# A change to a kernel

A Trainium2 kernel in raw Bass. Each change is traced through the code before it is run; then its result is given, and at the end why.

## The inputs

The reference program's inputs, by name, type and shape:

~~~text
L0_attn_x: float32 [8, 256, 128]
L0_attn_gamma: float32 [128]
L0_attn_beta: float32 [128]
L0_attn_w_qkv: float32 [384, 128]
L0_ffn_wq: float32 [128, 128]
L0_ffn_wk: float32 [32, 128]
L0_ffn_wv: float32 [32, 128]
L0_ffn_wo: float32 [128, 128]
L0_ffn_q_gain: float32 [16]
L0_ffn_k_gain: float32 [4]
L0_ffn_fc_s1: float32 [8, 128, 64]
L0_ffn_fc_s2: float32 [8, 512, 64]
L0_ffn_fc_mix: float32 [8, 512, 128]
L0_ffn_fc_logits: float32 [8]
L0_ffn_pj_s1: float32 [8, 512, 64]
L0_ffn_pj_s2: float32 [8, 128, 64]
L0_ffn_pj_mix: float32 [8, 128, 512]
L0_ffn_pj_logits: float32 [8]
~~~

## The kernel

This version passes the check below. Parts that the changes do not touch are left out, as marked.

~~~python
from contextlib import ExitStack
import concourse.bass as bass
from concourse import mybir
F32 = mybir.dt.float32
BF16 = mybir.dt.bfloat16
U32 = mybir.dt.uint32
ALU = mybir.AluOpType
ACT = mybir.ActivationFunctionType
AX_X = mybir.AxisListType.X
P = 128
BATCH, SEQ, E = 8, 256, 128
HEADS, KV_HEADS, D = 16, 4, 8
GROUPS, QUADS = 4, 4
STRIP = 32
STRIPS = SEQ // STRIP
STREAMS = 4
TURNS = BATCH // STREAMS
TILES = SEQ // P
NHT = TILES * (HEADS + KV_HEADS)
ROWS = 3 * STRIP
MROWS = ROWS + QUADS
HID, BLK, BANK, TOPK = 512, 64, 8, 2
NB_IN = {"fc": E // BLK, "pj": HID // BLK}
SCALE = float(D) ** -0.5
LN_EPS, RMS_EPS = 1e-5, 1e-6
CONSTS = {}
# ... lines 27 to 31 left out
CONST_COLS = _at
def score_units():
    units = []
    for s in (7, 6, 5, 4):
        units += [[(s, 0, 2, 0)], [(s, 2, 2, 0)]]
    units += [[(3, 0, 4, 0)], [(2, 0, 4, 0)], [(1, 0, 4, 0), (0, 0, 4, 256)]]
    return units
def prob_units():
    units = []
    for a, b in ((0, None), (1, 7), (2, 6), (3, 5)):
        for g in (0, 2):
            unit = [(a, g, 2, 0)]
            if b is not None:
                unit.append((b, g, 2, 2 * (SEQ - STRIP * a)))
            units.append(unit)
    units.append([(4, 0, 4, 0)])
    return units
S_UNITS, P_UNITS = score_units(), prob_units()
NS, NP = len(S_UNITS), len(P_UNITS)
S_RING, T_RING, P_RING = 3, 2, 4
BLOCK_TICKS = 14
CORES = 2 * STREAMS
T_START = 3
UNIT_AT = {0: 0, 1: 1, 2: 2, 4: 3, 5: 4, 7: 5, 8: 6, 10: 7, 11: 8}
PRODUCT_AT = {3: 0, 6: 1, 9: 2, 12: 3, 13: 4}
T_TICKS = 14
S_USES = NS + 1
_SPLIT = [(0, "act", "high"), (1, "dve", "resid"), (1, "sp", "rows_high"), (2, "act", "mid"), (3, "sp", "rows_mid"),
          (3, "dve", "low"), (4, "sp", "rows_low"), (7, "dve", "bd_q"), (8, "dve", "bd_k0"),
          (9, "act", "bd_k1_0"), (10, "act", "bd_k1_1"), (11, "act", "bd_k1_2"), (12, "act", "bd_k1_3")]
CHAINS = {
    "load": [(0, "sp", "load")],
    "front": [(0, "dve", "ln_stats"), (0, "pool", "ln_root"), (1, "dve", "ln_out"), (2, "pe", "tr"),
              (3, "dve", "xt"), (3, "pe", "proj"), (6, "pe", "proj_v"), (7, "act", "vbd")]
             + [(4 + t, e, s) for t, e, s in _SPLIT],
    "middle": [(0, "pe", "perm"), (1, "dve", "residual"), (1, "dve", "ln_stats"), (1, "pool", "ln_root"), (2, "dve", "ln_out"),
               (2, "act", "squares"), (3, "dve", "rms_var"), (3, "pool", "rms_root"), (4, "dve", "rms_hat"), (5, "pe", "tr"),
               (6, "act", "xt"), (6, "pe", "proj_tok"), (7, "act", "tok_copy"), (7, "pe", "proj_v"), (8, "act", "vbd"),
# ... lines 70 to 72 left out
    "end": [(0, "pe", "wo"), (1, "dve", "residual"), (1, "act", "squares"), (1, "pool", "sum2"), (2, "dve", "rms_var"),
            (2, "pool", "rms_root"), (3, "dve", "rms_hat"), (4, "pe", "tr"), (5, "act", "xt"), (5, "pe", "fc0"),
            (6, "act", "relu0"), (6, "pe", "fc1"), (7, "dve", "square0"), (7, "act", "relu1"), (8, "dve", "square1"),
            (8, "pe", "pj"), (9, "dve", "last_sum"), (9, "dve", "ln_stats"), (9, "pool", "ln_root"), (10, "dve", "ln_out"),
            (11, "sp", "store")],
    "fold": [(0, "pe", "s1_tr"), (1, "dve", "s1_copy")]
            + [(m + t, e, f"{s}{m}") for m in range(2 * TOPK) for t, e, s in ((1, "pe", "mix"), (2, "act", "copy_a"), (2, "dve", "copy_b"), (3, "sp", "roll"))]
            + [(7, "pe", "fold_fc"), (8, "sp", "negatives"), (9, "pe", "fold_pj"), (10, "dve", "fold_copy"), (10, "pe", "fold_end")],
}
BD_K1 = ("bd_k1_0", "bd_k1_1", "bd_k1_2", "bd_k1_3")
FRONT_STEPS = ("perm", "tr", "proj", "proj_v", "proj_tok", "tr_qk", "wo", "fc0", "fc1", "pj")
class Schedule:
    def __init__(self, chains, maxima, products):
        self.maxima, self.products = maxima, products
        steps = [(start + t, n, i, engine, step, (kind, q)) for n, (start, kind, q) in enumerate(chains)
                 for i, (t, engine, step) in enumerate(CHAINS[kind])]
        self.steps = sorted(steps, key=lambda s: s[:3])
        self.ticks = max([self.steps[-1][0] + 1] + [start + NS + 2 for start, _ in maxima])
        self.count, self.use, taken, used = {}, {}, {}, [0, 0]
        for _, _, _, _, step, key in self.steps:
            taken[step] = taken.get(step, 0) + 1
            self.count[step, key] = taken[step]
            if step in FRONT_STEPS:
                bank = sum(used) % 2
                used[bank] += 1
                self.use[step, key] = (bank, used[bank])
    def maxima_at(self, tick):
        return [(i, core, tick - start) for i, (start, core) in enumerate(self.maxima) if 0 <= tick - start <= NS + 1]
    def products_at(self, tick):
        return [(i, core, UNIT_AT.get(tick - start), PRODUCT_AT.get(tick - start))
                for i, (start, core) in enumerate(self.products) if 0 <= tick - start < T_TICKS]
    def at(self, tick, engine):
        return [(step, key) for t, _, _, e, step, key in self.steps if t == tick and e == engine]
PROLOGUE = Schedule([(0, "front", 0), (9, "front", 1), (8, "fold", 0)], [(18, CORES)], [])
LOOP = Schedule([(0, "front", 2), (BLOCK_TICKS - 2, "front", 3)]
                + [((q + 1) * BLOCK_TICKS + T_START + 1, "middle", q) for q in range(STREAMS)]
                + [((q + 5) * BLOCK_TICKS + T_START, "end", q) for q in range(STREAMS)]
                + [((q + 5) * BLOCK_TICKS + 5, "load", q) for q in range(STREAMS)]
                + [(5 * BLOCK_TICKS + 13, "front", 0), (6 * BLOCK_TICKS + 13, "front", 1)],
                [(n * BLOCK_TICKS, n + 1) for n in range(CORES)],
                [(n * BLOCK_TICKS + (T_START if n else 0), n) for n in range(CORES)])
def keys_of(s):
    return STRIP * (s + 1)
def queries_of(s):
    return SEQ - STRIP * s
def build(nc, io, out):
    with ExitStack() as ctx:
        def sb(name, shape, dt=F32):
            return ctx.enter_context(nc.sbuf_tensor(name, shape, dt))
        def psum(name, shape, dt=F32):
            return ctx.enter_context(nc.psum_tensor(name, shape, dt))
        def sem(name):
            return ctx.enter_context(nc.semaphore(name))
        front = psum("front", [P, 2, 512])
        score = psum("score", [P, S_RING, 512])
        score_t = psum("score_t", [P, T_RING, 512])
        pv_bank = psum("pv_bank", [P, 512])
        cst = sb("cst", [P, CONST_COLS])
        def const(name):
            return cst[:, CONSTS[name][0]:CONSTS[name][1]]
        setup_ctx = ExitStack()
        def ts(name, shape, dt=F32):
            return setup_ctx.enter_context(nc.sbuf_tensor(name, shape, dt))
# ... lines 136 to 149 left out
        minus_half = sb("minus_half", [P, NHT])
        k_bd = [[sb(f"k_bd{q}_{n}", [MROWS, GROUPS * STRIPS, P], BF16) for n in range(2)] for q in range(STREAMS)]
        v_bd = [sb(f"v_bd{q}", [P, STRIPS, GROUPS, STRIP]) for q in range(STREAMS)]
        def per_stream(name, shape, dt=F32):
            return [sb(f"{name}{q}", shape, dt) for q in first_streams]
        def streams():
            return {
                "x_hat": per_stream("x_hat", [P, TILES, E]),
                "x1": per_stream("x1_", [P, TILES, E]), "y1": per_stream("y1_", [P, TILES, E]), "x2": per_stream("x2_", [P, TILES, E]),
                "x_t": per_stream("x_t", [P, SEQ]), "y_t": per_stream("y_t", [P, SEQ]),
                "q_rows": per_stream("q_rows", [MROWS, 2, GROUPS, SEQ], BF16),
                "k_rows": per_stream("k_rows", [ROWS, GROUPS, SEQ], BF16),
                "q_bd": per_stream("q_bd", [ROWS, GROUPS * STRIPS, P], BF16),
                "bn": per_stream("bn", [P, TILES, 6]), "mv": per_stream("mv", [P, TILES, 2]),
                "var_ln": per_stream("var_ln", [P, TILES]), "rstd_ln": per_stream("rstd_ln", [P, TILES]),
                "sumsq": per_stream("sumsq", [P, TILES]), "var_rms": per_stream("var_rms", [P, TILES]),
                "rstd_rms": per_stream("rstd_rms", [P, TILES])}
        x_in = [sb(f"x_in{q}", [P, TILES, E]) for q in range(STREAMS)]
        first_streams = (0, 1)
        S = streams()
        parts = sb("parts", [P, 3, 2 * SEQ], BF16)
        qk_res = sb("qk_res", [P, 2 * SEQ])
# ... lines 172 to 196 left out
        first_streams = (2, 3)
        for name, tiles in streams().items():
            S[name] += tiles
        x_hat, x1, y1, x2, x_t, y_t = (S[n] for n in ("x_hat", "x1", "y1", "x2", "x_t", "y_t"))
        q_rows, k_rows, q_bd = (S[n] for n in ("q_rows", "k_rows", "q_bd"))
        bn, mv, var_ln, rstd_ln, sumsq, var_rms, rstd_rms = (S[n] for n in ("bn", "mv", "var_ln", "rstd_ln", "sumsq", "var_rms", "rstd_rms"))
        junk = sb("junk", [P, E])
        qk_tok, qk_sq, qk_n = (sb(n, [P, NHT * D]) for n in ("qk_tok", "qk_sq", "qk_n"))
        qk_c, qk_s = qk_tok, qk_sq
        head_ss, head_var, head_rt, head_rr, head_rg = (sb(n, [P, NHT]) for n in ("head_ss", "head_var", "head_rt", "head_rr", "head_rg"))
        rot = sb("rot", [P, 2 * SEQ])
        relu = sb("relu", [P, 2 * SEQ])
        hid_t = sb("hid_t", [P, 4, SEQ])
        probs = sb("probs", [P, P_RING, 512])
        rden = sb("rden", [P, SEQ])
        cst_in, wqkv_in, w_in, affine_in, gain_done, logit_in, bank_in = (sem(n) for n in (
            "cst_in", "wqkv_in", "w_in", "affine_in", "gain_in_done", "logit_in", "bank_in"))
        top_done, exp_done, coef_done, coefp_done, coefb_done = (sem(n) for n in ("top_done", "exp_done", "coef_done", "coefp_done", "coefb_done"))
# ... lines 215 to 217 left out
        pool_set, set_chain = sem("pool_set"), sem("set_chain")
        turn_sems = []
        def tsem(name):
            s = sem(name)
            turn_sems.append(s)
            return s
        done = {n: tsem(n + "_done") for n in (
            "ln_stats", "ln_root", "ln_out", "squares", "rms_var", "rms_root", "rms_hat", "high", "mid", "low",
            "vbd", "bd_q", "bd_k0", "bd_k1_3", "head_sums", "head_root", "head_norm", "rope_cos", "rope_sin", "rope_add",
            "sum2", "square0", "square1")}
        loaded = [tsem(f"loaded{q}") for q in range(STREAMS)]
        front_full = [tsem("front0_full"), tsem("front1_full")]
        front_read = [tsem("front0_read"), tsem("front1_read")]
        rows_q0, rows_k0, rows_p1, stored = (tsem(n) for n in ("rows_q0", "rows_k0", "rows_p1", "stored"))
        s_done, s_read, m_ready, m_in = (tsem(n) for n in ("s_done", "s_read", "m_ready", "m_in"))
        t_done, p_ready, pv_done, y_ready = (tsem(n) for n in ("t_done", "p_ready", "pv_done", "y_ready"))
        dve_order = tsem("dve_order")
        def flat(tile):
            return tile[:].rearrange("p t e -> p (t e)")
        def source(key):
            return "proj" if key[0] == "front" else "tr_qk"
        members = []
        def sync_setup(sp):
            sp.dma_start(logits[:, 0, :], io["fc_logits"].rearrange("(a b) -> a b", a=1)).then_inc(logit_in, 16)
            sp.dma_start(logits[:, 1, :], io["pj_logits"].rearrange("(a b) -> a b", a=1)).then_inc(logit_in, 16)
            sp.dma_start(cst[:], io["consts"]).then_inc(cst_in, 16)
            sp.dma_start(x_in[0][:], io["x"][0].rearrange("(t p) e -> p t e", p=P)).then_inc(loaded[0], 16)
            sp.dma_start(w_raw[:, 0:3, :], io["w_qkv"].rearrange("(s p) e -> p s e", p=P)).then_inc(wqkv_in, 16)
            sp.dma_start(gamma[:], io["gamma"].rearrange("(a b) -> a b", b=1)).then_inc(affine_in, 16)
            sp.dma_start(beta[:], io["beta"].rearrange("(a b) -> a b", b=1)).then_inc(affine_in, 16)
            sp.dma_start(w_raw[:, 3, :], io["wq"]).then_inc(w_in, 16)
            sp.dma_start(w_raw[:, 4, :], io["wo"]).then_inc(w_in, 16)
            sp.dma_start(wkv_raw[0:32, :], io["wk"]).then_inc(w_in, 16)
            sp.dma_start(wkv_raw[32:64, :], io["wv"]).then_inc(w_in, 16)
# ... lines 252 to 269 left out
            for q in range(1, STREAMS):
                sp.dma_start(x_in[q][:], io["x"][q].rearrange("(t p) e -> p t e", p=P)).then_inc(loaded[q], 16)
            sp.dma_start(gain_in[:, 0:HEADS], io["q_gain"].partition_broadcast(P)).then_inc(gain_done, 16)
            sp.dma_start(gain_in[:, HEADS:], io["k_gain"].partition_broadcast(P)).then_inc(gain_done, 16)
        def sync_negatives(sp):
            sp.wait_ge(b16_ready, 1)
            for q in range(STREAMS):
                for n in range(2):
                    src = negsel[ROWS:MROWS, :].rearrange("p (o n) -> p o n", o=1).to_broadcast([QUADS, GROUPS * STRIPS, P])
                    sp.dma_start(k_bd[q][n][ROWS:MROWS, :, :], src).then_inc(neg_in, 16)
        def pool_setup(pool):
            nc.gpsimd.memset(minus_half[:], -0.5).then_inc(pool_set, 1)
            for q in range(STREAMS):
                nc.gpsimd.memset(v_bd[q][:], 0.0).then_inc(pool_set, 1)
            pool.wait_ge(pool_set, 1 + STREAMS)
        def scalar_setup(act):
            act.wait_ge(coef_done, 1)
            nc.scalar.activation(coef_tmp[:, 1, :], coef_tmp[:, 0, :], ACT.Exp).then_inc(exp_done, 1)
            act.wait_ge(pool_set, 1 + STREAMS)
        def vector_setup(dve):
            n_chain = [0]
            def link(ins):
                n_chain[0] += 1
                ins.then_inc(set_chain, 1)
                dve.wait_ge(set_chain, n_chain[0])
            dve.wait_ge(logit_in, 32)
            for w in range(2):
                nc.vector.max(top_v[:, w, :], logits[:, w, :]).then_inc(set_chain, 1)
                n_chain[0] += 1
            dve.wait_ge(set_chain, n_chain[0])
# ... lines 300 to 304 left out
            link(nc.vector.reciprocal(coef[:, :, 0], coef_tmp[:, 2, :]))
            nc.vector.tensor_tensor(coef[:, :, 1], coef[:, :, 0], coef_tmp[:, 1, :], ALU.mult).then_inc(coef_done, 1)
            dve.wait_ge(cst_in, 16)
            nc.vector.tensor_copy(ident_b[:], const("ident"))
# ... lines 309 to 321 left out
        def vector_fold(dve, step):
            if step == "s1_copy":
                dve.wait_ge(w_tr, 1)
                nc.vector.tensor_copy(wqk_t[:, 0:P], score[:, 0, 0:128])
                nc.vector.tensor_copy(wqk_t[:, P:P + 32], score[:, 0, 128:160])
                for g in range(GROUPS):
                    nc.vector.tensor_copy(wv_t[1][:].rearrange("p (j g c) -> p j g c", j=4, g=4)[:, :, g, :],
                                          score[:, 0, 160:192].rearrange("p (j c) -> p j c", j=4))
                nc.vector.tensor_copy(wo_t[:], score[:, 0, 256:384]).then_inc(w_ready, 1)
                dve.wait_ge(coefp_done, 1)
                nc.vector.tensor_copy(coef_b[:], score[0:BLK, 2, 0:4]).then_inc(coefb_done, 1)
                dve.wait_ge(s1_tr, 1)
                for k in range(TOPK):
                    nc.vector.tensor_copy(fc_s1_t[k][:], pv_bank[0:BLK, k * P:(k + 1) * P])
                    ins = nc.vector.tensor_copy(pj_s1_t[k][:], score_t[0:BLK, k, :])
                ins.then_inc(s1_ready, 1)
                dve.wait_ge(coefb_done, 1)
            elif step == "fold_copy":
                dve.wait_ge(folded, 2)
                nc.vector.tensor_copy(w_fc[:], score_t[:, 0, :])
                nc.vector.tensor_copy(w_pj[:].rearrange("p t n -> p (t n)"), pv_bank[:]).then_inc(fold_read, 1)
                for name, full in (("cos", cos_t), ("sin", sin_t)):
                    for t in range(TILES):
                        one = const(name)[:, t * D:(t + 1) * D].rearrange("p (o c) -> p o c", o=1)
                        nc.vector.tensor_copy(full[:, t * P:(t + 1) * P].rearrange("p (h c) -> p h c", c=D),
                                              one.to_broadcast([P, HEADS, D]))
                        nc.vector.tensor_copy(full[:, SEQ + t * 32:SEQ + (t + 1) * 32].rearrange("p (h c) -> p h c", c=D),
                                              one.to_broadcast([P, KV_HEADS, D]))
                dve.wait_ge(gain_done, 32)
                for at, h, src in ((0, HEADS, gain_in[:, 0:HEADS]), (TILES * HEADS, KV_HEADS, gain_in[:, HEADS:])):
                    ins = nc.vector.tensor_copy(gain[:, at:at + TILES * h].rearrange("p (t h) -> p t h", t=TILES),
                                                src.rearrange("p (o h) -> p o h", o=1).to_broadcast([P, TILES, h]))
                ins.then_inc(fold_read, 1)
                dve.wait_ge(fold_read, 2)
            else:
                m = int(step[-1])
                dve.wait_ge(mixed, m + 1)
                if m >= 2:
                    dve.wait_ge(roll_in[m - 2], 16)
                for rep in range(2):
                    ins = nc.vector.tensor_scalar(twice_at(m, 1, rep), mixed_at(m, 1), coef_b[:, m:m + 1], None, ALU.mult)
                ins.then_inc(read_b, 1)
        def scalar_fold(act, step):
            m = int(step[-1])
            act.wait_ge(coefb_done, 1)
            act.wait_ge(mixed, m + 1)
            if m >= 2:
                act.wait_ge(roll_in[m - 2], 16)
            for rep in range(2):
                ins = nc.scalar.activation(twice_at(m, 0, rep), mixed_at(m, 0), ACT.Copy, scale=coef_b[:, m:m + 1])
            ins.then_inc(read_a, 1)
        def sync_fold(sp, step):
            if step == "negatives":
                return sync_negatives(sp)
            m = int(step[-1])
            sp.wait_ge(read_a, m + 1)
            sp.wait_ge(read_b, m + 1)
            n_in = NB_IN["fc"] if m < 2 else NB_IN["pj"]
            shift = (members[m] % n_in) * (1024 // n_in)
            both = twice[m % 2][:].rearrange("p a n -> p (a n)")
            sp.dma_start(rolled[m][:], both[:, bass.ds(shift, 1024)]).then_inc(roll_in[m], 16)
        def mix_bank(m, half):
            return (score if m % 2 == 0 else score_t)[0:BLK, half, :]
        def mixed_at(m, half):
            if m < 2:
                return mix_bank(m, half).rearrange("p (g t e) -> p g t e", g=2, t=4)
            return mix_bank(m, half).rearrange("p (g e) -> p g e", g=8)
        def twice_at(m, half, rep):
            if m < 2:
                return twice[m % 2][:, rep, :].rearrange("p (g t h e) -> p g t h e", g=2, t=4, h=2)[:, :, :, half, :]
            return twice[m % 2][:, rep, :].rearrange("p (g h e) -> p g h e", g=8, h=2)[:, :, half, :]
# ... lines 393 to 460 left out
        def sync_program(sp, plan, x_rows, o_rows):
            for tick in range(plan.ticks):
                for step, key in plan.at(tick, "sp"):
                    kind, q = key
                    n = plan.count[step, key]
                    if kind == "fold":
                        sync_fold(sp, step)
                    elif step == "load":
                        if q < 2:
                            sp.wait_ge(y_ready, STREAMS + q + 1)
                        else:
                            bank, use = plan.use["perm", ("middle", q)]
                            sp.wait_ge(front_read[bank], use)
                        sp.dma_start(x_in[q][:], x_rows[q]).then_inc(loaded[q], 16)
                    elif step == "store":
                        sp.wait_ge(done["ln_out"], plan.count["ln_out", key])
                        sp.dma_start(o_rows[q], x2[q][:]).then_inc(stored, 16)
                    else:
                        name, moves = {
                            "rows_high": ("high", ((q_rows, 0, 0, 0), (q_rows, 0, 1, 0), (k_rows, 0, 0, 0), (k_rows, 0, 2, 0))),
                            "rows_mid": ("mid", ((q_rows, 0, 2, 1), (k_rows, 0, 1, 1))),
                            "rows_low": ("low", ((k_rows, 1, 0, 0), (k_rows, 1, 1, 1), (k_rows, 1, 2, 2),
                                                 (q_rows, 1, 0, 2), (q_rows, 1, 1, 1), (q_rows, 1, 2, 0)))}[step]
                        sp.wait_ge(done[name], plan.count[name, key])
                        if step == "rows_low" and n > 1:
                            sp.wait_ge(done["bd_k1_3"], n - 1)
                        for rows, n_pass, block, part in moves:
                            signal = rows_p1 if n_pass else (rows_q0 if rows is q_rows else rows_k0)
                            at = SEQ if rows is q_rows else 0
                            if rows is q_rows:
                                dst = q_rows[q][:, n_pass]
                            else:
                                dst = k_rows_p1[:] if n_pass else k_rows[q][:]
                            sp.dma_start(dst[32 * block:32 * block + 32], parts[:, part, at:at + SEQ]).then_inc(signal, 16)
                for i, core, u in plan.maxima_at(tick):
                    if u == NS + 1:
                        sp.wait_ge(s_read, (i + 1) * S_USES)
                        for j in range(QUADS):
                            sp.dma_start(q_rows[core % STREAMS][ROWS + j:ROWS + j + 1].rearrange("p a g (s n) -> p (a g s) n", n=STRIP),
                                         mx_t[:, STRIP * j:STRIP * j + STRIP]).then_inc(m_in, 16)
            sp.wait_ge(m_in, 64 * len(plan.maxima))
            for q in range(STREAMS):
                sp.wait_ge(loaded[q], 16)
            if plan.products:
                sp.wait_ge(stored, 16 * STREAMS)
        def pool_program(pool, plan):
            for tick in range(plan.ticks):
                for step, key in plan.at(tick, "pool"):
                    kind, q = key
                    if step == "ln_root":
                        pool.wait_ge(done["ln_stats"], plan.count["ln_stats", key])
                        nc.gpsimd.tensor_tensor(rstd_ln[q][:], var_ln[q][:], minus_half[:, 0:TILES], ALU.pow).then_inc(done[step], 1)
                    elif step == "rms_root":
                        pool.wait_ge(done["rms_var"], plan.count["rms_var", key])
                        nc.gpsimd.tensor_tensor(rstd_rms[q][:], var_rms[q][:], minus_half[:, 0:TILES], ALU.pow).then_inc(done[step], 1)
                    elif step == "rope_cos":
                        pool.wait_ge(done["head_norm"], plan.count["head_norm", key])
                        nc.gpsimd.tensor_tensor(qk_c[:], qk_n[:], cos_t[:], ALU.mult).then_inc(done[step], 1)
                    elif step == "rope_add":
                        pool.wait_ge(done["rope_cos"], plan.count["rope_cos", key])
                        pool.wait_ge(done["rope_sin"], plan.count["rope_sin", key])
                        nc.gpsimd.tensor_tensor(rot[:, SEQ:].rearrange("p (a c g) -> p a g c", c=D, g=4),
                                                qk_c[:, 0:SEQ].rearrange("p (a g c) -> p a g c", g=4, c=D),
                                                qk_s[:, 0:SEQ].rearrange("p (a g c) -> p a g c", g=4, c=D), ALU.add)
                        keys = [t[:, SEQ:].rearrange("p (a o c) -> p a o c", o=1, c=D).to_broadcast([P, 2 * QUADS, GROUPS, D]) for t in (qk_c, qk_s)]
                        nc.gpsimd.tensor_tensor(rot[:, 0:SEQ].rearrange("p (a c g) -> p a g c", c=D, g=4), keys[0], keys[1], ALU.add).then_inc(done[step], 1)
                    else:
                        bank, n = plan.use["wo", key]
                        pool.wait_ge(front_read[bank], n)
                        nc.gpsimd.tensor_tensor(flat(x1[q]), flat(x2[q]), flat(y1[q]), ALU.add).then_inc(done[step], 1)
        def scalar_program(act, plan):
            for tick in range(plan.ticks):
# ... lines 533 to 602 left out
                for step, key in plan.at(tick, "act"):
                    if step in BD_K1:
# ... lines 605 to 609 left out
                        if j == QUADS - 1:
                            ins.then_inc(done[step], 1)
        def vector_program(dve, plan):
            n_order = [0]
            def link(ins):
                n_order[0] += 1
                ins.then_inc(dve_order, 1)
                dve.wait_ge(dve_order, n_order[0])
            def step_of(step, key):
                kind, q = key
                if kind == "fold":
                    vector_fold(dve, step)
                elif step == "ln_stats":
                    if kind == "front":
                        if q < 2:
                            dve.wait_ge(loaded[q], 16)
                        src = x_in[q]
                    else:
                        src = x1[q]
                    for t in range(TILES):
                        ins = nc.vector.bn_stats(bn[q][:, t, :], src[:, t, :])
                    link(ins)
                    for t in range(TILES):
                        ins = nc.vector.bn_aggr(mv[q][:, t, :], bn[q][:, t, :])
                    link(ins)
                    nc.vector.tensor_scalar(var_ln[q][:], mv[q][:, :, 1], LN_EPS, None, ALU.add).then_inc(done[step], 1)
                elif step == "ln_out":
                    src, dst = {"front": (x_in, x_hat), "middle": (x1, y1), "end": (x1, x2)}[kind]
                    dve.wait_ge(done["ln_root"], plan.count["ln_root", key])
                    for t in range(TILES):
                        ins = nc.vector.tensor_scalar(dst[q][:, t, :], src[q][:, t, :], mv[q][:, t, 0:1], rstd_ln[q][:, t:t + 1],
                                                      ALU.subtract, ALU.mult)
                    ins.then_inc(done[step], 1)
                elif step == "rms_var":
                    dve.wait_ge(done["squares"], TILES * plan.count["squares", key])
                    nc.vector.tensor_scalar(var_rms[q][:], sumsq[q][:], 1.0 / E, RMS_EPS, ALU.mult, ALU.add).then_inc(done[step], 1)
                elif step == "rms_hat":
                    dve.wait_ge(done["rms_root"], plan.count["rms_root", key])
                    src = y1[q] if kind == "middle" else x2[q]
                    for t in range(TILES):
                        ins = nc.vector.tensor_scalar(x_hat[q][:, t, :], src[:, t, :], rstd_rms[q][:, t:t + 1], None, ALU.mult)
                    ins.then_inc(done[step], 1)
                elif step == "xt":
                    bank, use = plan.use["tr", key]
                    dve.wait_ge(front_full[bank], use)
                    nc.vector.tensor_scalar(x_t[q][:], front[:, bank, 0:SEQ], gamma[:, 0:1], beta[:, 0:1], ALU.mult, ALU.add).then_inc(front_read[bank], 1)
                elif step == "residual":
                    bank, use = plan.use["perm" if kind == "middle" else "wo", key]
                    a, dst = (x_in, x1) if kind == "middle" else (y1, x2)
                    dve.wait_ge(front_full[bank], use)
                    nc.vector.tensor_tensor(flat(dst[q]), flat(a[q]), front[:, bank, 0:SEQ], ALU.add).then_inc(front_read[bank], 1)
                    dve.wait_ge(front_read[bank], use)
                elif step == "last_sum":
# ... lines 663 to 704 left out
            for tick in range(plan.ticks):
# ... lines 706 to 708 left out
                for i, core, u in plan.maxima_at(tick):
                    use = i * S_USES + min(u, NS)
                    if u < NS:
                        dve.wait_ge(s_done, use + 1)
                        for strip, g0, ng, off in S_UNITS[u]:
                            w = keys_of(strip)
                            ins = nc.vector.tensor_reduce(mx[:, g0:g0 + ng, strip],
                                                          score[:, use % S_RING, off:off + ng * w].rearrange("p (g k) -> p g k", g=ng),
                                                          AX_X, ALU.max)
                        ins.then_inc(s_read, 1)
                    elif u == NS:
                        dve.wait_ge(s_read, use)
# ... lines 721 to 723 left out
                    else:
                        dve.wait_ge(s_done, use + 1)
                        if i:
                            dve.wait_ge(m_in, 64 * i)
                        nc.vector.tensor_copy(mx_t[:], score[0:64, use % S_RING, 0:64].bitcast(BF16)).then_inc(s_read, 1)
                for i, core, _, pr in plan.products_at(tick):
                    if pr == 4:
                        dve.wait_ge(pv_done, (i + 1) * 5)
                        link(nc.vector.reciprocal(rden[:], pv_bank[:, SEQ:]))
                        nc.vector.tensor_tensor(y_t[core % STREAMS][:], pv_bank[:, 0:SEQ], rden[:], ALU.mult).then_inc(y_ready, 1)
                for step, key in plan.at(tick, "dve"):
                    if step in ("bd_q", "bd_k0"):
                        step_of(step, key)
        def tensor_program(pe, plan):
            ident = const("ident")
            def made_by(core):
                if core < 2:
                    return None
                return ("middle" if STREAMS <= core < CORES else "front", core % STREAMS)
            def scores(i, core, u):
                q, use = core % STREAMS, i * S_USES + u
                if u == 0 and made_by(core):
                    pe.wait_ge(done["bd_k0"], plan.count["bd_k0", made_by(core)])
                if use >= S_RING:
                    pe.wait_ge(s_read, use - S_RING + 1)
# ... lines 749 to 784 left out
            def product(core, pr):
# ... lines 786 to 788 left out
                if pr == 0:
                    if core:
                        pe.wait_ge(y_ready, core)
                    if made_by(core):
                        bank, use = plan.use["proj_v", made_by(core)]
# ... lines 794 to 806 left out
            def step_of(step, key):
                kind, q = key
                bank, use = plan.use[step, key]
                dst = front[:, bank, :]
                if step == "perm":
                    pe.wait_ge(y_ready, q + 1)
                elif step == "wo":
                    pe.wait_ge(y_ready, STREAMS + q + 1)
                elif step == "tr":
                    stage = "ln_out" if kind == "front" else "rms_hat"
                    pe.wait_ge(done[stage], plan.count[stage, key])
                elif step in ("proj", "proj_v", "proj_tok", "fc0", "fc1"):
                    b, u = plan.use["tr", key]
                    pe.wait_ge(front_read[b], u)
                elif step == "tr_qk":
                    pe.wait_ge(done["rope_add"], plan.count["rope_add", key])
                elif step == "pj":
                    pe.wait_ge(done["square1"], plan.count["square1", key])
                if use > 1:
                    pe.wait_ge(front_read[bank], use - 1)
                layer = 0 if kind == "front" else 1
                if step in ("perm", "tr", "wo", "pj", "proj_tok"):
                    for t in range(TILES):
                        cols = slice(t * P, (t + 1) * P)
                        if step == "perm":
                            mm = pe.transpose(dst[:, cols], y_t[q][:, cols], const("perm"))
                        elif step == "tr":
                            mm = pe.transpose(dst[:, cols], x_hat[q][:, t, :], ident)
                        elif step == "wo":
                            mm = pe.matmul(dst[:, cols], y_t[q][:, cols], wo_t[:], start=(t == 0), stop=True, skip_group_check=True)
                        elif step == "proj_tok":
                            pe.matmul(dst[:, cols], x_t[q][:, cols], wqk_t[:, 0:P], start=(t == 0), stop=True, skip_group_check=True)
                            mm = pe.matmul(dst[:, SEQ + t * 32:SEQ + (t + 1) * 32], x_t[q][:, cols], wqk_t[:, P:], start=False, stop=True, skip_group_check=True)
                        else:
                            for h in range(4):
                                mm = pe.matmul(dst[:, cols], hid_t[:, h, cols], w_pj[:, h, :], start=(t == 0 and h == 0), stop=(h == 3), skip_group_check=True)
                elif step == "proj":
                    pe.matmul(dst[:, 0:SEQ], wk_t[:], x_t[q][:], start=True, stop=True, skip_group_check=True)
                    mm = pe.matmul(dst[:, SEQ:], wq_t[:], x_t[q][:], start=False, stop=True, skip_group_check=True)
                elif step == "tr_qk":
                    for t in range(2 * TILES):
                        mm = pe.transpose(dst[:, t * P:(t + 1) * P], rot[:, t * P:(t + 1) * P], ident)
                elif step == "proj_v":
                    for s in range(STRIPS):
                        for j in range(QUADS):
                            mm = pe.matmul(dst[32 * j:32 * j + 32, s * 32:s * 32 + 32], x_t[q][:, STRIP * s:STRIP * s + STRIP],
                                           wv_t[layer][:, 32 * j:32 * j + 32], start=True, stop=True, skip_group_check=True)
                else:
                    for i in range(2):
                        h = 2 * int(step[-1]) + i
                        mm = pe.matmul(dst[:, i * SEQ:(i + 1) * SEQ], w_fc[:, h * P:(h + 1) * P], x_t[q][:], start=(i == 0), stop=True, skip_group_check=True)
                mm.then_inc(front_full[bank], 1)
# ... lines 859 to 878 left out
        def clear_turn():
            with nc.Block() as block:
                @block.sync
                def _(sp):
                    for s in turn_sems[0::5]:
                        sp.sem_clear(s)
                @block.gpsimd
                def _(pool):
                    for s in turn_sems[1::5]:
                        pool.sem_clear(s)
                @block.scalar
                def _(act):
                    for s in turn_sems[2::5]:
                        act.sem_clear(s)
                @block.vector
                def _(dve):
                    for s in turn_sems[3::5]:
                        dve.sem_clear(s)
                @block.tensor
                def _(pe):
                    for s in turn_sems[4::5]:
                        pe.sem_clear(s)
        x_flat = io["x"].rearrange("b n e -> (b n) e")
        o_flat = out.rearrange("b n e -> (b n) e")
        def rows_at(ap, at):
            return ap[bass.ds(at, SEQ)].rearrange("(t p) e -> p t e", p=P)
        with nc.Block() as block:
            @block.sync
            def _(sp):
                sync_setup(sp)
                sync_program(sp, PROLOGUE, None, None)
                sp.wait_ge(neg_in, 16 * 2 * STREAMS)
            @block.gpsimd
            def _(pool):
                pool_setup(pool)
                pool_program(pool, PROLOGUE)
            @block.scalar
            def _(act):
                scalar_setup(act)
                scalar_program(act, PROLOGUE)
            @block.vector
            def _(dve):
                vector_setup(dve)
                vector_program(dve, PROLOGUE)
            @block.tensor
            def _(pe):
                tensor_setup(pe)
                tensor_program(pe, PROLOGUE)
        clear_turn()
        with nc.Fori(0, TURNS) as turn:
            here = turn * (STREAMS * SEQ)
            after = (turn * (STREAMS * SEQ) + STREAMS * SEQ) % (BATCH * SEQ)
            x_rows = [rows_at(x_flat, after + q * SEQ) for q in range(STREAMS)]
            o_rows = [rows_at(o_flat, here + q * SEQ) for q in range(STREAMS)]
            with nc.Block() as block:
                @block.sync
                def _(sp):
                    sync_program(sp, LOOP, x_rows, o_rows)
                @block.gpsimd
                def _(pool):
                    pool_program(pool, LOOP)
                @block.scalar
                def _(act):
                    scalar_program(act, LOOP)
                @block.vector
                def _(dve):
                    vector_program(dve, LOOP)
                @block.tensor
                def _(pe):
                    tensor_program(pe, LOOP)
            clear_turn()
_INS = {"x": "L0_attn_x", "gamma": "L0_attn_gamma", "beta": "L0_attn_beta", "w_qkv": "L0_attn_w_qkv",
        "wq": "L0_ffn_wq", "wk": "L0_ffn_wk", "wv": "L0_ffn_wv", "wo": "L0_ffn_wo",
        "q_gain": "L0_ffn_q_gain", "k_gain": "L0_ffn_k_gain",
        "fc_s1": "L0_ffn_fc_s1", "fc_s2": "L0_ffn_fc_s2", "fc_mix": "L0_ffn_fc_mix", "fc_logits": "L0_ffn_fc_logits",
# ... lines 954 to 957 left out
    def part(name):
        return c[:, CONSTS[name][0]:CONSTS[name][1]]
# ... lines 960 to 977 left out
def kernel(**inputs):
# ... lines 979 to 984 left out
    for name, given in _INS.items():
        a = _np.ascontiguousarray(inputs[given])
        arrays[f"in_{name}"] = a
        io[name] = nc.dram_tensor(f"in_{name}", a.shape, _mybir.dt.from_np(a.dtype), kind="ExternalInput").ap()
    arrays["in_consts"] = _constants()
    io["consts"] = nc.dram_tensor("in_consts", (P, CONST_COLS), _mybir.dt.float32, kind="ExternalInput").ap()
    out = nc.dram_tensor("out_x", (BATCH, SEQ, E), _mybir.dt.float32, kind="ExternalOutput").ap()
# ... lines 992 to 995 left out
~~~

## The check

Each version is built for the chip and then run in the instruction-level simulator with its race detector on. The run must end, and the outputs must be finite and agree with the reference within bounds. A version can fail by a data race, a semaphore race, a deadlock, NaN or inf, wrong values, a read of memory that it has not written, or a refusal by the build. The simulator fills memory that was never written with NaN and refuses most reads of bytes that still belong to an earlier tile.

## Change 1, to the kernel above

~~~diff
--- before.py
+++ after.py
@@ -57,13 +57,13 @@
 T_TICKS = 14
 S_USES = NS + 1
 _SPLIT = [(0, "act", "high"), (1, "dve", "resid"), (1, "sp", "rows_high"), (2, "act", "mid"), (3, "sp", "rows_mid"),
-          (3, "dve", "low"), (4, "sp", "rows_low"), (7, "dve", "bd_q"), (8, "dve", "bd_k0"),
+          (3, "dve", "low"), (4, "sp", "rows_low"), (6, "dve", "bd_q"), (7, "dve", "bd_k0"),
           (9, "act", "bd_k1_0"), (10, "act", "bd_k1_1"), (11, "act", "bd_k1_2"), (12, "act", "bd_k1_3")]
 CHAINS = {
     "load": [(0, "sp", "load")],
     "front": [(0, "dve", "ln_stats"), (0, "pool", "ln_root"), (1, "dve", "ln_out"), (2, "pe", "tr"),
-              (3, "dve", "xt"), (3, "pe", "proj"), (6, "pe", "proj_v"), (7, "act", "vbd")]
-             + [(4 + t, e, s) for t, e, s in _SPLIT],
+              (3, "dve", "xt"), (4, "pe", "proj"), (6, "pe", "proj_v"), (7, "act", "vbd")]
+             + [(5 + t, e, s) for t, e, s in _SPLIT],
     "middle": [(0, "pe", "perm"), (1, "dve", "residual"), (1, "dve", "ln_stats"), (1, "pool", "ln_root"), (2, "dve", "ln_out"),
                (2, "act", "squares"), (3, "dve", "rms_var"), (3, "pool", "rms_root"), (4, "dve", "rms_hat"), (5, "pe", "tr"),
                (6, "act", "xt"), (6, "pe", "proj_tok"), (7, "act", "tok_copy"), (7, "pe", "proj_v"), (8, "act", "vbd"),
@@ -73,8 +73,8 @@
     "end": [(0, "pe", "wo"), (1, "dve", "residual"), (1, "act", "squares"), (1, "pool", "sum2"), (2, "dve", "rms_var"),
             (2, "pool", "rms_root"), (3, "dve", "rms_hat"), (4, "pe", "tr"), (5, "act", "xt"), (5, "pe", "fc0"),
             (6, "act", "relu0"), (6, "pe", "fc1"), (7, "dve", "square0"), (7, "act", "relu1"), (8, "dve", "square1"),
-            (8, "pe", "pj"), (9, "dve", "last_sum"), (9, "dve", "ln_stats"), (9, "pool", "ln_root"), (10, "dve", "ln_out"),
-            (11, "sp", "store")],
+            (9, "pe", "pj"), (10, "dve", "last_sum"), (10, "dve", "ln_stats"), (10, "pool", "ln_root"), (11, "dve", "ln_out"),
+            (12, "sp", "store")],
     "fold": [(0, "pe", "s1_tr"), (1, "dve", "s1_copy")]
             + [(m + t, e, f"{s}{m}") for m in range(2 * TOPK) for t, e, s in ((1, "pe", "mix"), (2, "act", "copy_a"), (2, "dve", "copy_b"), (3, "sp", "roll"))]
             + [(7, "pe", "fold_fc"), (8, "sp", "negatives"), (9, "pe", "fold_pj"), (10, "dve", "fold_copy"), (10, "pe", "fold_end")],
@@ -83,6 +83,7 @@
 FRONT_STEPS = ("perm", "tr", "proj", "proj_v", "proj_tok", "tr_qk", "wo", "fc0", "fc1", "pj")
 class Schedule:
     def __init__(self, chains, maxima, products):
+        self.keys = [(kind, q) for _, kind, q in chains]
         self.maxima, self.products = maxima, products
         steps = [(start + t, n, i, engine, step, (kind, q)) for n, (start, kind, q) in enumerate(chains)
                  for i, (t, engine, step) in enumerate(CHAINS[kind])]
@@ -104,13 +105,15 @@
     def at(self, tick, engine):
         return [(step, key) for t, _, _, e, step, key in self.steps if t == tick and e == engine]
 PROLOGUE = Schedule([(0, "front", 0), (9, "front", 1), (8, "fold", 0)], [(18, CORES)], [])
-LOOP = Schedule([(0, "front", 2), (BLOCK_TICKS - 2, "front", 3)]
+CARRIED = STREAMS - 1
+LOOP = Schedule([(0, "end", CARRIED), (0, "front", 2), (BLOCK_TICKS - 1, "front", 3)]
                 + [((q + 1) * BLOCK_TICKS + T_START + 1, "middle", q) for q in range(STREAMS)]
-                + [((q + 5) * BLOCK_TICKS + T_START, "end", q) for q in range(STREAMS)]
-                + [((q + 5) * BLOCK_TICKS + 5, "load", q) for q in range(STREAMS)]
-                + [(5 * BLOCK_TICKS + 13, "front", 0), (6 * BLOCK_TICKS + 13, "front", 1)],
+                + [((q + 5) * BLOCK_TICKS + T_START, "end", q) for q in range(CARRIED)]
+                + [((5 + min(q, 1)) * BLOCK_TICKS + 5, "load", q) for q in range(STREAMS)]
+                + [(5 * BLOCK_TICKS + 12, "front", 0), (6 * BLOCK_TICKS + 12, "front", 1)],
                 [(n * BLOCK_TICKS, n + 1) for n in range(CORES)],
                 [(n * BLOCK_TICKS + (T_START if n else 0), n) for n in range(CORES)])
+EPILOGUE = Schedule([(0, "end", CARRIED)], [], [])
 def keys_of(s):
     return STRIP * (s + 1)
 def queries_of(s):
@@ -155,8 +158,8 @@
         def streams():
             return {
                 "x_hat": per_stream("x_hat", [P, TILES, E]),
-                "x1": per_stream("x1_", [P, TILES, E]), "y1": per_stream("y1_", [P, TILES, E]), "x2": per_stream("x2_", [P, TILES, E]),
-                "x_t": per_stream("x_t", [P, SEQ]), "y_t": per_stream("y_t", [P, SEQ]),
+                "x1": per_stream("x1_", [P, TILES, E]), "x2": per_stream("x2_", [P, TILES, E]),
+                "x_t": per_stream("x_t", [P, SEQ]),
                 "q_rows": per_stream("q_rows", [MROWS, 2, GROUPS, SEQ], BF16),
                 "k_rows": per_stream("k_rows", [ROWS, GROUPS, SEQ], BF16),
                 "q_bd": per_stream("q_bd", [ROWS, GROUPS * STRIPS, P], BF16),
@@ -165,6 +168,8 @@
                 "sumsq": per_stream("sumsq", [P, TILES]), "var_rms": per_stream("var_rms", [P, TILES]),
                 "rstd_rms": per_stream("rstd_rms", [P, TILES])}
         x_in = [sb(f"x_in{q}", [P, TILES, E]) for q in range(STREAMS)]
+        y1 = [sb(f"y1_{q}", [P, TILES, E]) for q in range(STREAMS)]
+        y_t = [sb(f"y_t{q}", [P, SEQ]) for q in range(STREAMS)]
         first_streams = (0, 1)
         S = streams()
         parts = sb("parts", [P, 3, 2 * SEQ], BF16)
@@ -197,7 +202,7 @@
         first_streams = (2, 3)
         for name, tiles in streams().items():
             S[name] += tiles
-        x_hat, x1, y1, x2, x_t, y_t = (S[n] for n in ("x_hat", "x1", "y1", "x2", "x_t", "y_t"))
+        x_hat, x1, x2, x_t = (S[n] for n in ("x_hat", "x1", "x2", "x_t"))
         q_rows, k_rows, q_bd = (S[n] for n in ("q_rows", "k_rows", "q_bd"))
         bn, mv, var_ln, rstd_ln, sumsq, var_rms, rstd_rms = (S[n] for n in ("bn", "mv", "var_ln", "rstd_ln", "sumsq", "var_rms", "rstd_rms"))
         junk = sb("junk", [P, E])
@@ -281,7 +286,9 @@
             nc.gpsimd.memset(minus_half[:], -0.5).then_inc(pool_set, 1)
             for q in range(STREAMS):
                 nc.gpsimd.memset(v_bd[q][:], 0.0).then_inc(pool_set, 1)
-            pool.wait_ge(pool_set, 1 + STREAMS)
+            nc.gpsimd.memset(y1[CARRIED][:], 0.0).then_inc(pool_set, 1)
+            nc.gpsimd.memset(y_t[CARRIED][:], 0.0).then_inc(pool_set, 1)
+            pool.wait_ge(pool_set, 3 + STREAMS)
         def scalar_setup(act):
             act.wait_ge(coef_done, 1)
             nc.scalar.activation(coef_tmp[:, 1, :], coef_tmp[:, 0, :], ACT.Exp).then_inc(exp_done, 1)
@@ -498,11 +505,12 @@
                         for j in range(QUADS):
                             sp.dma_start(q_rows[core % STREAMS][ROWS + j:ROWS + j + 1].rearrange("p a g (s n) -> p (a g s) n", n=STRIP),
                                          mx_t[:, STRIP * j:STRIP * j + STRIP]).then_inc(m_in, 16)
-            sp.wait_ge(m_in, 64 * len(plan.maxima))
-            for q in range(STREAMS):
-                sp.wait_ge(loaded[q], 16)
-            if plan.products:
-                sp.wait_ge(stored, 16 * STREAMS)
+            if plan.maxima:
+                sp.wait_ge(m_in, 64 * len(plan.maxima))
+                for q in range(STREAMS):
+                    sp.wait_ge(loaded[q], 16)
+            if plan is not PROLOGUE:
+                sp.wait_ge(stored, 16 * sum(kind == "end" for kind, _ in plan.keys))
         def pool_program(pool, plan):
             for tick in range(plan.ticks):
                 for step, key in plan.at(tick, "pool"):
@@ -810,7 +818,7 @@
                 dst = front[:, bank, :]
                 if step == "perm":
                     pe.wait_ge(y_ready, q + 1)
-                elif step == "wo":
+                elif step == "wo" and q != CARRIED:
                     pe.wait_ge(y_ready, STREAMS + q + 1)
                 elif step == "tr":
                     stage = "ln_out" if kind == "front" else "rms_hat"
@@ -929,7 +937,8 @@
             here = turn * (STREAMS * SEQ)
             after = (turn * (STREAMS * SEQ) + STREAMS * SEQ) % (BATCH * SEQ)
             x_rows = [rows_at(x_flat, after + q * SEQ) for q in range(STREAMS)]
-            o_rows = [rows_at(o_flat, here + q * SEQ) for q in range(STREAMS)]
+            before = (turn * (STREAMS * SEQ) + (BATCH - STREAMS) * SEQ) % (BATCH * SEQ)
+            o_rows = [rows_at(o_flat, (before if q == CARRIED else here) + q * SEQ) for q in range(STREAMS)]
             with nc.Block() as block:
                 @block.sync
                 def _(sp):
@@ -947,6 +956,22 @@
                 def _(pe):
                     tensor_program(pe, LOOP)
             clear_turn()
+        with nc.Block() as block:
+            @block.sync
+            def _(sp):
+                sync_program(sp, EPILOGUE, None, [rows_at(o_flat, (BATCH - STREAMS + q) * SEQ) for q in range(STREAMS)])
+            @block.gpsimd
+            def _(pool):
+                pool_program(pool, EPILOGUE)
+            @block.scalar
+            def _(act):
+                scalar_program(act, EPILOGUE)
+            @block.vector
+            def _(dve):
+                vector_program(dve, EPILOGUE)
+            @block.tensor
+            def _(pe):
+                tensor_program(pe, EPILOGUE)
 _INS = {"x": "L0_attn_x", "gamma": "L0_attn_gamma", "beta": "L0_attn_beta", "w_qkv": "L0_attn_w_qkv",
         "wq": "L0_ffn_wq", "wk": "L0_ffn_wk", "wv": "L0_ffn_wv", "wo": "L0_ffn_wo",
         "q_gain": "L0_ffn_q_gain", "k_gain": "L0_ffn_k_gain",
~~~

### Trace

1. The diff, hunk by hunk.
 - `_SPLIT`: `bd_q` and `bd_k0` move one tick earlier.
 - `front` chain: `proj` moves 3→4 and the split offset 4→5.
 - `end` chain: `pj` through `store` move one tick later (store at +12).
 - `Schedule`: gains `self.keys`.
 - `LOOP`: `("end", 3)` now starts at tick 0; front 3 at 13; ends 0..2 stay; loads at 75, 89, 89, 89; fronts 0 and 1 at 82 and 96. New `EPILOGUE`.
 - `y1`, `y_t`: allocated for all four streams ahead of the setup tiles.
 - `pool_setup`: memsets of `y1[3]` and `y_t[3]`; the count becomes 7.
 - `sync_program`: tail waits become conditional.
 - `wo`: skips the `y_ready` wait for q = 3.
 - `o_rows[3]` uses `before`; an epilogue block is added.

2. Front chain. `bd_k0` was at 4+8=12 and is now at 5+7=12. `bd_k1_3` moves from 16 to 17. In `LOOP`, front 2 gives `bd_k0` at 12, and scores of core 2 start at 14. Front 3 gives it at 25, for scores at 28. Front 0 gives it at 94, for core 8 at 98. Each producer tick precedes its consumer. The use of `k_bd[q][1]` sits in left-out lines. The products of core 2 start at 31, after its `bd_k1_3` at 17.

3. Does the carried end collide with front 3 over shared per-stream tiles? End 3 runs at ticks 0..12 and front 3 from 13. DVE writes `x_hat[3]` at tick 14; PE read it at tick 4. The DVE `last_sum` body is left out, but its own end `ln_out` waits for `ln_root`, so `var_ln[3]` is free. `x_t[3]` is read by fc0 and fc1, and each later front-bank write by PE waits on `front_read`. Front 3's `xt` waits `front_full` for its `tr`. PE matmuls complete in program order, as the Trainium skill's TensorE page states, so fc0 and fc1 have read `x_t[3]` by then. That hazard is closed by `dve.wait_ge(front_full[bank], use)`.

4. Loads. Load 0 at 75 waits `y_ready >= 5`; the product of core 4 starts at 59 and pr 4 falls at 72. Load 1 at 89 waits for 6, and core 5 gives it at 73+13=86. Loads 2 and 3 at 89 wait for `front_read` of `perm`, whose residuals run at 47 and 61. `x_in[2]` and `x_in[3]` are next read in the following turn, after SP's `loaded` waits and the block end. The moved loads have their data ready and overwrite nothing still needed.

5. Output rows. Turn 0: `before` = (0+1024)%2048 = 1024, so q=3 writes rows 1792.., batch 7, from placeholder data. Turn 1: (1024+1024)%2048 = 0, so rows 768.., batch 3. The epilogue writes batch 7 again. SP waits `stored` at 16·4 = 64 in each turn, which matches four `end` keys (0, 1, 2 and the carried one), and 16 in the epilogue. The two writes of batch 7 are ordered.

6. First-turn contents. `y_t[3]` and `y1[3]` are zeroed by Pool. `x2[3]` then comes from residual as 0 + front, where front is zero times `wo_t`. `x1[3]` is written by `sum2`. The roots use variance plus 1e-6 or 1e-5, so no infinity arises. Pool waits for 3+4=7 increments: one for `minus_half`, four for `v_bd`, two new. ACT waits for `1 + STREAMS` = 5 on `pool_set`. Seven increments from one engine are possible and the wait is still monotone; the consumers of the new tiles are in a later block.

7. Space. Two more streams of `y1` and `y_t` now exist during setup: 4 · 1024 B = 4 KiB per partition. The setup tiles are in left-out lines, so the total cannot be formed.

8. Is every tick of the schedule still walked? The limit is `max([self.steps[-1][0] + 1] + [start + NS + 2 for start, _ in maxima])`; products are not in it. Before the change, end 3 began at 8·14+3=115 and its store fell at 126, so `ticks` was 127.
 Now the last steps are:
 - end 2: 7·14+3+12 = 113.
 - front 1: 96+5+12 = 113 (`bd_k1_3`).
 - middle 3: starts at 60; part of its list is left out. Its `bd_k0` must come before core 7's scores at 84, so a tail as late as 114 would be 54 ticks into a chain paced at 14 per block.
 - loads: 89.
 Maxima: NS = 8+3 = 11, and 98+13 = 111. Hence `ticks` = 114, and `range(plan.ticks)` covers 0..113.

9. Products. Core 7 starts at 7·14+3 = 101. `PRODUCT_AT` = {3:0, 6:1, 9:2, 12:3, 13:4}, giving pr 0 at 104, pr 3 at 113 and pr 4 at 101+13 = 114. For comparison, core 6 starts at 87 and has pr 4 at 100, which is walked. Core 0 has pr 4 at 13. Only core 7's last product falls off the end.

10. Consequence on DVE, whose code is printed: `if pr == 4: dve.wait_ge(pv_done, (i + 1) * 5)`, then the reciprocal, then the write of `y_t[core % STREAMS]` with `y_ready` +1. For i=7 none of this is emitted. The next printed text after the tick loop is `def tensor_program`, so no tail makes up for it. `y_ready` ends at 7.

11. Does something then hang? The only wait for 8 would have been `wo` of q=3, at `STREAMS + q + 1`. The diff removes it with `and q != CARRIED`. The loads need at most 6, `perm` at most 4, and `product` waits for `core`, at most 7. SP's tail waits on `m_in`, `loaded` and `stored` only. `clear_turn` zeroes the rest. No printed wait is left unmet.

12. What does the carried `wo` read? `y_t[3]` was last written at i=3, tick 45+13=58: the first attention's output for stream 3. The second attention's output is never stored. So turn 1's end 3 (batch 3) and the epilogue (batch 7) multiply the first-layer output by `wo_t` and add `y1[3]`. The bytes were written and are finite.

13. Weighing. The missing tick 114 is decided at build time and hits every run. No wait exposes it, and the stale tile is initialised, so neither a hang nor NaN comes first. Setup space and the unseen bodies are lesser doubts. The forecast is finite but wrong outputs for batches 3 and 7.

Verdict before the run: it gives wrong values (chance of passing: 4 in 100).

### Result

The version failed with a data race.

~~~text
RaceCondition: Single-core race (core 0)
WRITE(var_ln0) without proper synchronization with prior op READ(var_ln0) which is Pool instruction #42, but this WRITE is only synchronized with Pool instructions through #41.
Prior Instruction I-1155 :  PL TensorTensor wait:S[ln_stats_done]>=8 out=[dt.float32@rstd_ln0_set:[[2, 128], [1, 2]]] in=[dt.float32@var_ln0_set:[[2, 128], [1, 2]], dt.float32@minus_half_set:[[40, 128], [1, 2]]] op=AluOpType.pow  update:S[ln_root_done]++1
Current Instruction I-2133 : DVE TensorScalarPtr wait:S[dve_order]>=41 out=[dt.float32@var_ln0_set:[[2, 128], [1, 2]]] in=[dt.float32@mv0_set+1:[[4, 128], [2, 2]], 0.00001] op0=AluOpType.add reverse0=False op1=AluOpType.bypass reverse1=False apply_transpose=False is_tensor_scalar_addr=False is_scalar_tensor_tensor=False is_tensor_tensor_scan=False negate_second_output=False  update:S[ln_stats_done]++1
~~~

## Trying a fix

Pool #42, I-1155, reads `var_ln0` after `ln_stats_done` reaches 8. DVE's I-2133 overwrites it, knowing Pool only through #41. In `LOOP` the eighth `ln_stats` is front 0's at tick 82; the ninth is end 0's at 73+10=83. Front 0's `ln_out`, which waits for that root, is also at 83, but end 0 stands earlier in the chain list, so its `ln_stats` goes first and also overwrites `mv[0]`. Front 1 repeats this at 96 and 97. Both the move from 13 to 12 and the later end tail cause it. A front must start no earlier than its end's `ln_out`: ticks 84 and 98. The list order then puts `ln_out` first. Starting there keeps the new end spacing. Separately, steps 8 to 10 hold, so `ticks` also needs the products.

~~~diff
--- before.py
+++ after.py
@@ -89,5 +89,6 @@
                  for i, (t, engine, step) in enumerate(CHAINS[kind])]
         self.steps = sorted(steps, key=lambda s: s[:3])
-        self.ticks = max([self.steps[-1][0] + 1] + [start + NS + 2 for start, _ in maxima])
+        self.ticks = max([self.steps[-1][0] + 1] + [start + NS + 2 for start, _ in maxima]
+                         + [start + T_TICKS for start, _ in products])
         self.count, self.use, taken, used = {}, {}, {}, [0, 0]
         for _, _, _, _, step, key in self.steps:
@@ -111,5 +112,5 @@
                 + [((q + 5) * BLOCK_TICKS + T_START, "end", q) for q in range(CARRIED)]
                 + [((5 + min(q, 1)) * BLOCK_TICKS + 5, "load", q) for q in range(STREAMS)]
-                + [(5 * BLOCK_TICKS + 12, "front", 0), (6 * BLOCK_TICKS + 12, "front", 1)],
+                + [(6 * BLOCK_TICKS, "front", 0), (7 * BLOCK_TICKS, "front", 1)],
                 [(n * BLOCK_TICKS, n + 1) for n in range(CORES)],
                 [(n * BLOCK_TICKS + (T_START if n else 0), n) for n in range(CORES)])
~~~

At ticks 84 and 98 DVE finishes the end's `ln_out`, which waited for Pool's root, before the front's `ln_stats`. Front 0's `bd_k0` falls at 96, before core 8's scores at 98. Front 1 ends at 115, so `ticks` is 116 and core 7's product at 114 is walked, even without the added term. The order of uses of the `front` banks changes; each printed release still precedes its reuse. Left-out waits and setup space remain the main risk. Chance of passing: 80 in 100.

The patched version passed the check.

The pass confirms that the new starts remove the race; it was not run on a chip. The patch cures the fault, but gives up the earlier front starts: 84 and 98 lie one tick after the passing kernel's. The added `start + T_TICKS` gives 115 beside the fronts' 116. "A front must start no earlier than its end's `ln_out`" is false: start 81 puts its `ln_out` at 82, before end 0's `ln_stats` at 83 (a start that was not run).

## Why change 1 failed

The rule comes from the message: a write must be synchronized with the prior read. Since front and end share one `var_ln[q]` and `mv[q]`, one chain's `ln_out`, with its `ln_root` wait, has to be emitted before the other's `ln_stats`. The passing kernel had end 0's `ln_stats` at 82 and its `ln_out` at 83, ahead of front 0's `ln_stats`.

A chip would give wrong values (not run): the code also rewrites `mv[0]` before front 0's `ln_out` reads it, whatever the race does.

The second fault's rule: `ticks` has to reach past every product's last tick.

The trace in hindsight. Step 3 tested only end 3 against front 3 (statistics at 10 and 13) and closed `var_ln[3]` with "its own end `ln_out` waits for `ln_root`". No step set end 0 beside front 0, or end 1 beside front 1. Step 2 compared the new front ticks only with scores and products.

Step 3 also treated `x_hat[3]` as safe because PE reads it at tick 4 and DVE writes at 14; tick numbers order nothing between engines.

The second fault of steps 8 to 12 stands by the arithmetic: 114 ticks, last product at 114, `y_ready` ending at 7. Its wrong values were not run. The patched version does not have it, since its `ticks` is 116. Ranking it first was the error: the race at tick 83 is met earlier.

To carry over. When chains in a static schedule are shifted by a tick, list for every pair that shares a per-stream scratch tile the emitted order of write, cross-engine read and the consumer's wait, including the tie order inside one tick.
